# A change to a kernel

A Trainium2 kernel in raw Bass. Each change is traced through the code before it is run; then its result is given, and at the end why.

## The inputs

The reference program's inputs, by name, type and shape:

~~~text
L0_attn_x: float32 [8, 256, 128]
L0_attn_W_in: float32 [256, 128]
L0_attn_W_conv: float32 [128, 1, 4]
L0_attn_b_conv: float32 [128]
L0_attn_W_xproj: float32 [32, 128]
L0_attn_W_dt: float32 [128, 128]
L0_attn_b_dt: float32 [128]
L0_attn_A_log: float32 [128, 16]
L0_attn_ln_gamma: float32 [128]
L0_attn_ln_beta: float32 [128]
L0_attn_W_out: float32 [128, 128]
L0_attn_b_out: float32 [128]
L0_ffn_gate_w: float32 [8, 128]
L0_ffn_gate_up_w: float32 [8, 1024, 128]
L0_ffn_down_w: float32 [8, 128, 512]
~~~

## The kernel

This version passes the check below. Parts that the changes do not touch are left out, as marked.

~~~python
from contextlib import ExitStack
import concourse.bass as bass
from concourse import mybir
ALU = mybir.AluOpType
ACT = mybir.ActivationFunctionType
AX = mybir.AxisListType
F32 = mybir.dt.float32
F32R = mybir.dt.float32r
BF16 = mybir.dt.bfloat16
I32 = mybir.dt.int32
I16 = mybir.dt.int16
U32 = mybir.dt.uint32
P = 128
B, L, D = 8, 256, 128
T = B * L
C = T // P
GROUPS, GC = 4, C // 4
GT = GC * P
E, F, TOPK = 8, 512, 2
FC = F // P
J = TOPK * C
NT = (T * TOPK - E) // P + E
RING = 3
HEAD = 5
LOOPS = (NT - 1 - HEAD) // RING
GU = 2 * F
WCOLS = GU + FC * D
N = 16
TAPS = 4
PAD = TAPS
BLEN = L + PAD
EPS = 1e-5
BC_PARTS = 3
BCR = BC_PARTS * 2 * N
IN_BANK, Z_BANK, DT_BANK, BC_BANK, DECAY_BANK = 2, 4, 6, 7, 4
Y_BANK = (0, 1, 7, 6)
TURN_BANK = (0, 0, 0)
LOGITS_BANK = (2, 2, 2, 4)
ARRIVALS = 4
DVE_EXPERTS = (2, 3)
POOL_EXPERTS = tuple(e for e in range(E) if e not in DVE_EXPERTS)
ACT_GROUPS = 2
DVE_DELTAS = 3
SPARE_BANK = 5
LAG = 4
K_IOTA, K_TRI, K_CENTRE, K_IDENT = 0, P, 2 * P, 3 * P
K_TILE = 4 * P
K_BLOCK = K_TILE + C
K_P = K_BLOCK + J
K_SEL = K_P + 1
K_COLS = K_SEL + 2 * N
V_BCONV, V_BDT, V_GAMMA, V_BETA, V_CONV = 0, 1, 2, 3, 4
V_ALOG = V_CONV + TAPS
V_COLS = V_ALOG + N
M_INX, M_INZ, M_DT, M_OUT, M_BOUT, M_BC = 0, D, 2 * D, 3 * D, 4 * D, 5 * D
M_GATE = M_BC + BCR
M_COLS = M_GATE + E
assert GU == 2 * FC * D
assert HEAD + LOOPS * RING == NT - 1
def past(value):
    return not isinstance(value, int) or value > 0
def tile_steps(engine, step):
    for i in range(1, HEAD):
        step(i, i % RING)
    with engine.Fori(0, LOOPS) as m:
        for u in range(RING):
            step(m * RING + (HEAD + u), (HEAD + u) % RING)
    step(NT - 1, (NT - 1) % RING)
def macaron_block(nc, x_in, experts_in, consts_in, vectors_in, mats_in, out):
    with ExitStack() as ctx:
        def sb(name, shape, dt=F32):
            return ctx.enter_context(nc.sbuf_tensor(name, shape, dt))
        def sem(name):
            return ctx.enter_context(nc.semaphore(name))
        xn_dram = [nc.dram_tensor(f"xn_rows_{l}", (T, D), F32).ap() for l in range(2)]
        y_dram = [nc.dram_tensor(f"expert_rows_{l}", (TOPK * T, D), F32).ap() for l in range(2)]
        ps = ctx.enter_context(nc.psum_tensor("ps", [P, 8, 512], F32))
# ... lines 78 to 108 left out
        lg = sb("lg", [P, C, E])
        shared = sb("shared", [P, max(8 * GT, C * E * E + (T // GROUPS) * TOPK + 3 * J * NT // 2)])
        beats = shared[:, 0:C * E * E].rearrange("p (c e o) -> p c e o", c=C, e=E)
        rank = sb("rank", [P, C, E])
# ... lines 113 to 128 left out
        JP = J // GROUPS
# ... lines 130 to 156 left out
        ybuf = [rows.rearrange("p (k c d) -> p k c d", k=TOPK, c=GC) for rows in
                [ring_space[:, i * TOPK * GT:(i + 1) * TOPK * GT] for i in range(3)] + [gate[:, 0:TOPK * GT]]]
        arrival = [staging[:, 0, :], staging[:, 1, :], gate[:, 0:WCOLS],
                   hidden[:].rearrange("p r f -> p (r f)")]
        delta = xn[:].rearrange("p c d -> p (c d)")
        hc = shared[:, 0:4 * GT].rearrange("p (r t) -> p r t", r=4)
        silu = shared[:, 4 * GT:6 * GT].rearrange("p (r t) -> p r t", r=2)
        soft = shared[:, 0:4 * GT]
        c_row = shared[:, 4 * GT:8 * GT].rearrange("p (r t) -> p r t", r=4)
        bc = sb("bc", [P, T], BF16)
        bc_rest = hidden[0:2 * 2 * N, 2, :]
        rings = ring_space[:, 0:6 * GT].rearrange("p (r t) -> p r t", r=6)
        out_scaled = shared[:, 0:4 * GT].rearrange("p (q t) -> p q t", q=GROUPS)
        bx, hs = [rings[:, 0], rings[:, 1], gelu, hact], rings[:, 2:6]
        consts_in_s, vectors_in_s, mats_in_s = sem("consts_loaded"), sem("vectors_loaded"), sem("mats_loaded")
# ... lines 172 to 196 left out
        xz_done, silu_done, gate_ready = sem("xz_done"), sem("silu_done"), sem("gate_ready")
        proj_done, abs_done, exp_done, log_done = sem("proj_done"), sem("abs_done"), sem("exp_done"), sem("log_done")
        pos_done = sem("pos_done")
        dg_ready, bc_hi_done, bc_rest_done, bc_mid_done, bc_ready = (
            sem("dg_ready"), sem("bc_hi_done"), sem("bc_rest_done"), sem("bc_mid_done"), sem("bc_ready"))
        cb_added, decay_padded, delta_ready = sem("cb_added"), sem("decay_padded"), sem("delta_ready")
        pool_delta_ready, pool_dg_ready = sem("pool_delta_ready"), sem("pool_dg_ready")
        b_spread, c_spread, c_copied, decay_ready = sem("b_spread"), sem("c_spread"), sem("c_copied"), sem("decay_ready")
        bx_ready, h_ready, hc_ready, hc_summed = sem("bx_ready"), sem("h_ready"), sem("hc_ready"), sem("hc_summed")
# ... lines 206 to 209 left out
        def spread(ap, axis, shape):
            return ap.unsqueeze(axis).to_broadcast(shape)
        def batch_pair(q):
            return xnT[:, 2 * q:2 * q + 2, PAD:BLEN]
        def grp(g):
            return slice(g * GC, (g + 1) * GC)
        def wait_normalised(engine, s, g):
            if s == 2 and g >= ACT_GROUPS:
                engine.wait_ge(xn_last_ready, g - ACT_GROUPS + 1)
            else:
                engine.wait_ge(xn_ready, s * GROUPS + g + 1)
        def w_rest(engine, e, done):
            engine.wait_ge(w_hi_done, e + 1)
            come = arrival[e % ARRIVALS]
            engine.tensor_tensor(w_lo[:, e, :], come[:, 0:GU], w_hi[:, e, :].bitcast(F32), ALU.subtract)
            engine.tensor_tensor(w_down[:, e, :, 1, :], come[:, GU:WCOLS].rearrange("p (f d) -> p f d", f=FC),
                                 w_down[:, e, :, 0, :].bitcast(F32), ALU.subtract).then_inc(done, 1)
        block = ctx.enter_context(nc.Block())
        @block.sync
        def _(sp):
# ... lines 230 to 237 left out
            for l in range(2):
# ... lines 239 to 243 left out
                if l == 0:
                    for e in range(ARRIVALS, E):
                        before = e - ARRIVALS
                        sp.wait_ge(w_hi_done, before + 1)
                        if before in DVE_EXPERTS:
                            sp.wait_ge(w_lo_by_dve, DVE_EXPERTS.index(before) + 1)
                        else:
                            sp.wait_ge(w_lo_by_pool, POOL_EXPERTS.index(before) + 1)
                        sp.dma_start(arrival[e % ARRIVALS], experts_in[:, e, :]).then_inc(w_loaded[e % ARRIVALS], 16)
# ... lines 253 to 262 left out
        def _(pool):
            order = [0]
            def chain(ins):
                order[0] += 1
                ins.then_inc(pool_order, 1)
                pool.wait_ge(pool_order, order[0])
# ... lines 269 to 271 left out
            pool.memset(xnT[:, :, 0:PAD], 0.0).then_inc(xnT_padded, 1)
            chain(pool.memset(neg_half[:], -0.5))
            def rsqrt(s, g):
                v = grp(g)
                pool.wait_ge(var_ready, s * GROUPS + g + 1)
                pool.tensor_tensor(rstd[:, v], var_e[:, v], neg_half[:, v], ALU.pow).then_inc(rstd_ready, 1)
            def rsqrt_y(g):
                v = grp(g)
                pool.wait_ge(yvar_ready, g + 1)
                pool.tensor_tensor(yrstd[:, v], var_y[:, v], neg_half[:, v], ALU.pow).then_inc(yrstd_ready, 1)
            def ffn(l):
                t0 = l * NT
                def get(t):
                    r = t % RING
                    if t >= RING:
                        pool.wait_ge(x_turned, t0 + t - RING + 1)
                    pool.indirect_dma_start(
                        out=xg[:, r, :], out_offset=None, in_=xn_dram[l],
                        in_offset=bass.IndirectOffsetOnAxis(ap=get_i[:, t:t + 1].bitcast(U32), axis=0),
                        bounds_check=T - 1, oob_is_err=False).then_inc(gathered[r], 16)
                def put(t):
                    pool.wait_ge(y_ready, t0 + t + 1)
                    pool.indirect_dma_start(
                        out=y_dram[l], in_=ysb[:, t % RING, :], in_offset=None,
                        out_offset=bass.IndirectOffsetOnAxis(ap=put_i[:, t:t + 1].bitcast(U32), axis=0),
                        bounds_check=TOPK * T - 1, oob_is_err=False).then_inc(scattered[t % RING], 16)
# ... lines 298 to 309 left out
            def scale_experts(l, g):
                pool.wait_ge(y_loaded[g], 16 * TOPK * (l + 1))
                pool.tensor_tensor(ybuf[g][:, 1], ybuf[g][:, 1],
                                   spread(half_w[:, 1, grp(g)], 2, [P, GC, D]), ALU.mult).then_inc(y_scaled[1], 1)
            def mamba():
# ... lines 315 to 325 left out
                pool.wait_ge(cb_added, 1)
                for q in range(DVE_DELTAS, GROUPS):
                    cols = slice(q * GT, (q + 1) * GT)
                    pool.wait_ge(log_done, q + 1)
                    pool.wait_ge(pos_done, q + 1)
                    pool.tensor_tensor(delta[:, cols], delta[:, cols], soft[:, cols], ALU.add
                                       ).then_inc(pool_delta_ready, 1)
                    pool.wait_ge(pool_delta_ready, q - DVE_DELTAS + 1)
                    pool.tensor_tensor(gate[:, cols], gate[:, cols], delta[:, cols], ALU.mult).then_inc(pool_dg_ready, 1)
                    pool.wait_ge(pool_dg_ready, q - DVE_DELTAS + 1)
                def step(k, n, ring_new):
                    pool.wait_ge(h_ready, k + 1)
                    pool.wait_ge(c_copied, k + 1)
                    if not ring_new:
                        pool.wait_ge(hc_summed, k - 3)
                    pool.tensor_tensor(hc[:, n % 4, :], hs[:, n % 4, :], c_row[:, n % 4, :],
                                       ALU.mult).then_inc(hc_ready, 1)
# ... lines 343 to 361 left out
        def _(act):
            def copy_turned(s, g):
                act.wait_ge(xn_turned, s * GROUPS + g + 1)
                nc.scalar.copy(batch_pair(g), ps[:, TURN_BANK[s] + g % 2, :].rearrange("p (b t) -> p b t", b=2)
                               ).then_inc(xnT_ready, 1)
            order = [0]
            def normalise(g):
                act.wait_ge(shift_ready, g + 1)
                act.wait_ge(xn_stored[g], 16)
                for c in range(g * GC, (g + 1) * GC):
                    i = nc.scalar.activation(xn[:, c, :], x[:, c, :], ACT.Identity, bias=shift[:, c:c + 1],
                                             scale=rstd[:, c:c + 1])
                i.then_inc(xn_ready, 1)
            def scale_output(q):
                act.wait_ge(yrstd_ready, q + 1)
                act.wait_ge(out_done, q + 1)
                for c in range(GC):
                    i = nc.scalar.activation(out_scaled[:, q, c * P:(c + 1) * P], ps[:, 2 + q, c * P:(c + 1) * P],
                                             ACT.Copy, scale=yrstd[:, q * GC + c:q * GC + c + 1])
                i.then_inc(out_scaled_s, 1)
            def scale_experts(l, g):
                act.wait_ge(y_loaded[g], 16 * TOPK * (l + 1))
                for c in range(GC):
                    i = nc.scalar.activation(ybuf[g][:, 0, c, :], ybuf[g][:, 0, c, :], ACT.Copy,
                                             scale=half_w[:, 0, g * GC + c:g * GC + c + 1])
                i.then_inc(y_scaled[0], 1)
            def load_table(function, i):
                nc.scalar.activation(table_use[:, i:i + 1], consts[:, 0:1], function)
            def split_weights(e):
                act.wait_ge(w_loaded[e % ARRIVALS], 16 * (e // ARRIVALS + 1))
                come = arrival[e % ARRIVALS]
                nc.scalar.copy(w_hi[:, e, :], come[:, 0:GU])
                nc.scalar.copy(w_down[:, e, :, 0, :], come[:, GU:WCOLS].rearrange("p (f d) -> p f d", f=FC)
                               ).then_inc(w_hi_done, 1)
            def ffn(l):
# ... lines 397 to 400 left out
                def x_hi(t, r):
                    act.wait_ge(x_turned, t0 + t + 1)
                    if past(t0 + t - RING + 1):
                        act.wait_ge(up_done, t0 + t - RING + 1)
                    nc.scalar.copy(xT_hi[:, r, :], ps[:, 0, 0:P]).then_inc(xT_hi_done, 1)
                def act_gelu(t):
                    act.wait_ge(gate_done, t0 + t + 1)
                    if past(t0 + t):
                        act.wait_ge(hact_done, 2 * (t0 + t))
                    nc.scalar.activation(gelu, ps[:, 1, :], ACT.Gelu).then_inc(gelu_done, 1)
                def h_hi(t, r):
                    act.wait_ge(h_turned, t0 + t + 1)
                    if past(t0 + t - RING + 1):
                        act.wait_ge(down_done, t0 + t - RING + 1)
                    nc.scalar.copy(hT_hi[:, r, :], ps[:, 3, :]).then_inc(hT_hi_done, 1)
                def y_first(t):
                    act.wait_ge(down_done, t0 + t + 1)
                    if past(t0 + t):
                        act.wait_ge(y_ready, t0 + t)
                    nc.scalar.copy(ya[:], ps[:, 4, 0:D]).then_inc(ya_done, 1)
                def step(i, r):
                    if not (isinstance(i, int) and i == NT - 1):
                        x_hi(i + 1, (r + 1) % RING)
                    h_hi(i - 1, (r - 1) % RING)
                    act_gelu(i)
                    if not (isinstance(i, int) and i == 1):
                        y_first(i - 2)
                x_hi(0, 0)
                act_gelu(0)
                x_hi(1, 1)
                tile_steps(act, step)
                h_hi(NT - 1, (NT - 1) % RING)
                y_first(NT - 2)
                y_first(NT - 1)
            def mamba():
                def input_silu(q):
                    act.wait_ge(xz_done, q + 1)
                    if q >= 2:
                        act.wait_ge(gate_ready, q - 1)
                    nc.scalar.activation(silu[:, q % 2, :], ps[:, IN_BANK + q % 2, :], ACT.Silu,
                                         bias=vectors[:, V_BCONV:V_BCONV + 1]).then_inc(silu_done, 1)
                def split_bc(q):
                    cols = slice(q * GT, (q + 1) * GT)
                    act.wait_ge(proj_done, q + 1)
                    nc.scalar.copy(bc[0:BCR, cols], ps[0:BCR, BC_BANK, :]).then_inc(bc_hi_done, 1)
                    nc.scalar.activation(soft[:, cols], ps[:, DT_BANK, :], ACT.Abs,
                                         bias=vectors[:, V_BDT:V_BDT + 1]).then_inc(abs_done, 1)
                    act.wait_ge(bc_rest_done, q + 1)
                    nc.scalar.copy(bc[0:2 * 2 * N, cols], bc_rest).then_inc(bc_mid_done, 1)
                def exp_minus(cols, groups):
                    act.wait_ge(abs_done, groups)
                    nc.scalar.activation(soft[:, cols], soft[:, cols], ACT.Exp, scale=-1.0).then_inc(exp_done, 1)
                load_table(ACT.Silu, 0)
                for g in range(3):
                    scale_experts(0, g)
                for j in range(GROUPS + 2):
                    if j < GROUPS:
                        copy_turned(1, j)
                    if j + 3 < GROUPS:
                        scale_experts(0, j + 3)
                    if 1 <= j < GROUPS + 1:
                        input_silu(j - 1)
                    if j == GROUPS + 1:
                        exp_minus(slice(0, (GROUPS - 1) * GT), GROUPS - 1)
                    if j >= 2:
                        split_bc(j - 2)
                    if j == GROUPS:
                        load_table(ACT.Exp, 1)
                exp_minus(slice((GROUPS - 1) * GT, T), GROUPS)
                act.wait_ge(exp_done, 2)
                for q in range(GROUPS):
                    cols = slice(q * GT, (q + 1) * GT)
                    nc.scalar.activation(soft[:, cols], soft[:, cols], ACT.Ln, bias=1.0).then_inc(log_done, 1)
                def decay(q, n):
                    from_delta = delta[:, bass.ds(q * GT, GT)].rearrange("p (b t) -> p b t", b=2)[:, :, 1:L]
                    to = ps[:, DECAY_BANK + n % 2, :].rearrange("p (b t) -> p b t", b=2)[:, :, 1:L]
                    nc.scalar.activation(to, from_delta, ACT.Exp, scale=neg_a[:, n:n + 1]).then_inc(decay_ready, 1)
                def copy_c(k, n, first, ring_new):
                    act.wait_ge(c_spread, k + 1)
                    if not ring_new:
                        act.wait_ge(hc_ready, k - 3)
                    if not first:
                        act.wait_ge(h_ready, k)
                    nc.scalar.copy(c_row[:, n % 4, :], ps[:, 2 + n % 2, :]).then_inc(c_copied, 1)
                act.wait_ge(decay_padded, 1)
                act.wait_ge(delta_ready, 1)
                decay(0, 0)
                for n in range(N):
                    if n == N - 1:
                        act.wait_ge(delta_ready, DVE_DELTAS)
                        act.wait_ge(pool_delta_ready, GROUPS - DVE_DELTAS)
                    copy_c(n, n, n < 1, n < 4)
                    decay((n + 1) // N, (n + 1) % N)
                with act.Fori(1, GROUPS - 1) as q:
                    for n in range(N):
                        copy_c(q * N + n, n, False, False)
                        decay(q + (n + 1) // N, (n + 1) % N)
                for n in range(N):
                    copy_c((GROUPS - 1) * N + n, n, False, False)
                    if n + 1 < N:
                        decay(GROUPS - 1, n + 1)
            for g in range(GROUPS):
                copy_turned(0, g)
                if g:
                    split_weights(g - 1)
            for e in range(GROUPS - 1, E):
                split_weights(e)
            act.wait_ge(setup_mm, 1)
            nc.scalar.copy(conv_w[:].rearrange("p a b -> p (a b)"), ps[:, 5, :]).then_inc(setup_copied, 1)
            act.wait_ge(setup_mm, 2)
            nc.scalar.copy(out_w[:], ps[:, 6, 0:P]).then_inc(setup_copied, 1)
            nc.scalar.activation(neg_a[:], vectors[:, V_ALOG:V_ALOG + N], ACT.Exp).then_inc(act_order, 1)
            order[0] += 1
# ... lines 514 to 529 left out
        def _(pe):
            def keep_clock(n, bank=SPARE_BANK):
                for _ in range(n):
                    pe.matmul(ps[:, bank, :], ones_b[:], spread(ones_b[:], 1, [P, F // P, P]), start=True, stop=True)
            def turn_group(s, g):
                wait_normalised(pe, s, g)
                if g >= 2:
                    pe.wait_ge(xnT_ready, s * GROUPS + g - 1)
                for c in range(GC):
                    t = pe.transpose(ps[:, TURN_BANK[s] + g % 2, c * P:(c + 1) * P], xn[:, g * GC + c, :], ident)
                t.then_inc(xn_turned, 1)
            gu_hi, gu_lo = (w[:].rearrange("p e w -> p (e w)") for w in (w_hi, w_lo))
            dn_hi_lo = w_down[:].rearrange("p e f s d -> p (e f s d)")
            def split_product(acc, x_hi, x_lo, w_cols):
                pe.matmul(acc, x_hi, gu_hi[:, w_cols], start=True, stop=False)
                pe.matmul(acc, x_hi, gu_lo[:, w_cols], start=False, stop=False)
                return pe.matmul(acc, x_lo, gu_hi[:, w_cols], start=False, stop=True)
            def logits(l, g):
                pe.wait_ge(xnT_ready, 2 * l * GROUPS + g + 1)
                for c in range(GC):
                    at = 2 * g + c // 2, PAD + (c % 2) * P
                    m = pe.matmul(ps[:, LOGITS_BANK[g], (g * GC + c) * E:(g * GC + c + 1) * E],
                                  xnT[:, at[0], at[1]:at[1] + P], mats[:, M_GATE:M_GATE + E],
                                  start=True, stop=True)
                m.then_inc(logits_ready, 1)
# ... lines 555 to 569 left out
            def ffn(l):
                t0 = l * NT
                def turn_x(t, r, n):
                    pe.wait_ge(gathered[r], (l * (NT // RING) + n + 1) * 16)
                    if past(t0 + t):
                        pe.wait_ge(xT_ready, t0 + t)
                    pe.transpose(ps[:, 0, 0:P], xg[:, r, :], ident).then_inc(x_turned, 1)
                def gate_p(t, r):
                    pe.wait_ge(xT_ready, t0 + t + 1)
                    if past(t0 + t):
                        pe.wait_ge(gelu_done, t0 + t)
                    split_product(ps[:, 1, :], xT_hi[:, r, :], xT_lo[:, r, :],
                                  bass.ds(weights_at(r), F)).then_inc(gate_done, 1)
                def up_p(t, r):
                    if past(t0 + t):
                        pe.wait_ge(hact_done, 2 * (t0 + t))
                    split_product(ps[:, 2, :], xT_hi[:, r, :], xT_lo[:, r, :],
                                  bass.ds(weights_at(r) + F, F)).then_inc(up_done, 1)
                def turn_h(t):
                    if past(t0 + t):
                        pe.wait_ge(hT_ready, t0 + t)
                    for f in range(FC):
                        if f % 2 == 0:
                            pe.wait_ge(hact_done, 2 * (t0 + t) + f // 2 + 1)
                        m = pe.transpose(ps[:, 3, f * P:(f + 1) * P], hact[:, f * P:(f + 1) * P], ident)
                    m.then_inc(h_turned, 1)
                def down_p(t, r):
                    pe.wait_ge(hT_ready, t0 + t + 1)
                    if past(t0 + t):
                        pe.wait_ge(y_ready, t0 + t)
                    for f in range(FC):
                        w = weights_at(r) + 2 * f * D
                        pe.matmul(ps[:, 4, 0:2 * D], hT_hi[:, r, f * P:(f + 1) * P], dn_hi_lo[:, bass.ds(w, 2 * D)],
                                  start=(f == 0), stop=False, skip_group_check=True)
                        m = pe.matmul(ps[:, 4, 0:D], hT_lo[:, r, f * P:(f + 1) * P], dn_hi_lo[:, bass.ds(w, D)],
                                      start=False, stop=(f == FC - 1), skip_group_check=True)
                    m.then_inc(down_done, 1)
                def read_expert(t, r):
                    pe.reg_load(weights_reg[r], weights_i[0:1, bass.ds(t, 1)])
                def weights_at(r):
                    return pe.snap(weights_reg[r], min_val=0, max_val=(E - 1) * GU)
                pe.wait_ge(index_ready, l + 1)
                pe.wait_ge(w_lo_by_dve, len(DVE_EXPERTS))
                pe.wait_ge(w_lo_by_pool, len(POOL_EXPERTS))
                keep_clock(8)
                read_expert(0, 0)
                read_expert(1, 1)
# ... lines 617 to 620 left out
                def step(i, r):
                    after, before = (r + 1) % RING, (r + 1) % RING
                    if not (isinstance(i, int) and i == NT - 1):
                        n = (i + 1) // RING if isinstance(i, int) else turns_before(i, r)
                        turn_x(i + 1, after, n)
                    turn_h(i - 1)
                    gate_p(i, r)
                    up_p(i, r)
                    if not (isinstance(i, int) and i == 1):
                        down_p(i - 2, before)
                    if not (isinstance(i, int) and i == NT - 1):
                        read_expert(i + 1, after)
                def turns_before(i, r):
                    return loop_m[0] + (HEAD + (r - HEAD) % RING + 1) // RING
                loop_m = [None]
                for i in range(1, HEAD):
                    step(i, i % RING)
                with pe.Fori(0, LOOPS) as m:
                    loop_m[0] = m
                    for u in range(RING):
                        step(m * RING + (HEAD + u), (HEAD + u) % RING)
                step(NT - 1, (NT - 1) % RING)
                turn_h(NT - 1)
                down_p(NT - 2, (NT - 2) % RING)
                down_p(NT - 1, (NT - 1) % RING)
            def mamba():
                def through_w_in(q):
                    if q >= 2:
                        pe.wait_ge(gate_ready, q - 1)
                    pe.wait_ge(xnT_ready, GROUPS + q + 1)
                    for k in range(TAPS):
                        start = PAD - TAPS + 1 + k
                        pe.matmul(ps[:, IN_BANK + q % 2, :], conv_w[:, k, :], xnT[:, 2 * q:2 * q + 2, start:start + L],
                                  start=(k == 0), stop=(k == TAPS - 1))
                    pe.matmul(ps[:, Z_BANK + q % 2, :], mats[:, M_INZ:M_INZ + D], batch_pair(q),
                              start=True, stop=True).then_inc(xz_done, 1)
                def through_w_dt(q):
                    cols = slice(q * GT, (q + 1) * GT)
                    pe.wait_ge(gate_ready, q + 1)
                    if q:
                        pe.wait_ge(abs_done, q)
                        pe.wait_ge(pos_done, q)
                    pe.matmul(ps[0:BCR, BC_BANK, :], mats[:, M_BC:M_BC + BCR], gate[:, cols], start=True, stop=True)
                    pe.matmul(ps[:, DT_BANK, :], mats[:, M_DT:M_DT + D], gate[:, cols],
                              start=True, stop=True).then_inc(proj_done, 1)
                pe.wait_ge(x_moved, 1)
                keep_clock(7)
                for j in range(GROUPS + 2):
                    if 1 <= j < GROUPS + 1:
                        through_w_in(j - 1)
                    if j < GROUPS:
                        turn_group(1, j)
                    if j >= 2:
                        through_w_dt(j - 2)
                def spread_bc(q, n, first):
                    k = q * N + n
                    if not first:
                        pe.wait_ge(bx_ready, k - 1)
                    pe.matmul(ps[:, n % 2, :], sel_b[0:BCR, n:n + 1].to_broadcast([BCR, P]),
                              bc[0:BCR, bass.ds(q * GT, GT)], start=True, stop=True).then_inc(b_spread, 1)
                    if not first:
                        pe.wait_ge(c_copied, k - 1)
                    pe.matmul(ps[:, 2 + n % 2, :], sel_b[0:BCR, N + n:N + n + 1].to_broadcast([BCR, P]),
                              bc[0:BCR, bass.ds(q * GT, GT)], start=True, stop=True).then_inc(c_spread, 1)
                def sum_states(q, n, first):
                    k = q * N + n
                    pe.wait_ge(hc_ready, k + 1)
                    if n == 0 and not first:
                        pe.wait_ge(yT_ready, q)
                    pe.matmul(ps[:, 6, :], ident, hc[:, n % 4, :], start=(n == 0), stop=(n == N - 1)
                              ).then_inc(hc_summed, 1)
                pe.wait_ge(bc_ready, GROUPS)
                for n in range(LAG):
                    spread_bc(0, n, n < 2)
                for n in range(N):
                    sum_states(0, n, True)
                    spread_bc((n + LAG) // N, (n + LAG) % N, False)
                with pe.Fori(1, GROUPS - 1) as q:
                    for n in range(N):
                        sum_states(q, n, False)
                        spread_bc(q + (n + LAG) // N, (n + LAG) % N, False)
                def y_rows(q):
                    pe.wait_ge(yT_ready, q + 1)
                    for c in range(GC):
                        m = pe.transpose(ps[:, Y_BANK[q], c * P:(c + 1) * P], y_chunk(q, c), ident)
                    m.then_inc(y_turned, 1)
                def through_w_out(q):
                    for c in range(GC):
                        m = pe.matmul(ps[:, 2 + q, c * P:(c + 1) * P], y_chunk(q, c), out_w[:], start=True, stop=True)
                    m.then_inc(out_done, 1)
                def y_chunk(q, c):
                    return xnT[:, 2 * q + c // 2, PAD + (c % 2) * P:PAD + (c % 2 + 1) * P]
                for n in range(N):
                    if n == N - 1:
                        pe.wait_ge(bx_ready, GROUPS * N)
                        for q in range(GROUPS - 1):
                            y_rows(q)
                        pe.wait_ge(c_copied, GROUPS * N)
                        through_w_out(0)
                        through_w_out(1)
                    sum_states(GROUPS - 1, n, False)
                    if n + LAG < N:
                        spread_bc(GROUPS - 1, n + LAG, False)
                pe.wait_ge(h_ready, GROUPS * N)
                through_w_out(2)
                y_rows(GROUPS - 1)
                through_w_out(3)
                for g in range(GROUPS + 1):
                    if g < GROUPS:
                        turn_group(2, g)
                    if g:
                        logits(1, g - 1)
            weights_reg = [pe.alloc_register(f"weights_{r}") for r in range(RING)]
            pe.wait_ge(consts_in_s, 16)
            pe.wait_ge(xnT_padded, 1)
# ... lines 736 to 753 left out
        def _(dve):
            order = [0]
            def chain(ins):
                order[0] += 1
                ins.then_inc(dve_order, 1)
                dve.wait_ge(dve_order, order[0])
            def statistics(rows, g, ready_sem, var=var_e):
                for c in range(GC):
                    i = dve.bn_stats(stats[:, g * GC + c, :], rows(c))
                chain(i)
                for c in range(GC):
                    i = dve.bn_aggr(mv[:, g * GC + c, :], stats[:, g * GC + c, :])
                chain(i)
                dve.tensor_scalar(var[:, grp(g)], mv[:, grp(g), 1], EPS, None, ALU.add).then_inc(ready_sem, 1)
            def input_statistics(g):
                statistics(lambda c: x[:, g * GC + c, :], g, var_ready)
            def normalise(s, g):
                dve.wait_ge(rstd_ready, s * GROUPS + g + 1)
                if s:
                    dve.wait_ge(xn_stored[g], 16)
                for c in range(g * GC, (g + 1) * GC):
                    i = dve.tensor_scalar(xn[:, c, :], x[:, c, :], mv[:, c, 0:1], rstd[:, c:c + 1],
                                          ALU.subtract, ALU.mult)
                i.then_inc(xn_last_ready if s == 2 else xn_ready, 1)
            def mean_shift(g):
                dve.wait_ge(rstd_ready, 2 * GROUPS + g + 1)
                dve.scalar_tensor_tensor(out=shift[:, grp(g)], in0=mv[:, grp(g), 0], scalar=-1.0, in1=rstd[:, grp(g)],
                                         op0=ALU.mult, op1=ALU.mult).then_inc(shift_ready, 1)
            def route(l):
                for part in (slice(0, C - GC), slice(C - GC, C)):
                    n = part.stop - part.start
                    dve.wait_ge(logits_ready, l * GROUPS + part.stop // GC)
                    if part.start == 0:
                        dve.memset(shared[:, 0:C * E * E].rearrange("p (c o) -> p c o", c=C)[:, :, 0:E * E:E + 1], 0.0)
                    chain(dve.tensor_copy(lg[:, part, :].rearrange("p c e -> p (c e)"),
                                          ps[:, LOGITS_BANK[part.stop // GC - 1], part.start * E:part.stop * E]))
                    for e in range(E):
# ... lines 791 to 793 left out
                        if e < E - 1:
                            i = dve.tensor_tensor(beats[:, part, e, e + 1:E], lg[:, part, e + 1:E],
                                                  lg[:, part, e:e + 1].to_broadcast([P, n, E - 1 - e]), ALU.is_gt)
                    chain(i)
                    chain(dve.tensor_reduce(rank[:, part], beats[:, part], AX.X, ALU.add))
                dve.tensor_scalar(picked[:, 0:C, :], rank[:], 2.0, None, ALU.is_lt).then_inc(picked_ready, 1)
                dve.tensor_scalar(top[:, 0], rank[:], 0.0, None, ALU.is_equal)
                chain(dve.tensor_scalar(top[:, 1], rank[:], 1.0, None, ALU.is_equal))
                chain(dve.tensor_tensor(prod[:], top[:], spread(lg[:], 1, [P, TOPK, C, E]), ALU.mult))
                chain(dve.tensor_reduce(lsel[:], prod[:], AX.X, ALU.add))
                dve.tensor_tensor(ldiff[:], lsel[:, 1], lsel[:, 0], ALU.subtract).then_inc(ldiff_ready, 1)
                dve.wait_ge(prefix_ready, l + 1)
                counts = ps[:, 3, C * E:(C + 1) * E]
                chain(dve.tensor_tensor(over[:], spread(counts, 2, [P, E, C]),
                                        spread(consts[:, K_TILE:K_TILE + C], 1, [P, E, C]), ALU.is_gt))
                chain(dve.tensor_reduce(ntile[:], over[:], AX.X, ALU.add))
                chain(dve.tensor_tensor_scan(tile_end[:], ones_f[:], ntile[:], 0.0, ALU.mult, ALU.add))
                chain(dve.tensor_tensor(base[:], tile_end[:], ntile[:], ALU.subtract))
                chain(dve.scalar_tensor_tensor(out=slot[:], in0=spread(base[:], 1, [P, C, E]), scalar=float(P),
                                               in1=ps[:, 3, 0:C * E].rearrange("p (c e) -> p c e", e=E),
                                               op0=ALU.mult, op1=ALU.add))
                chain(dve.tensor_tensor(prod[:], top[:], spread(slot[:], 1, [P, TOPK, C, E]), ALU.mult))
                with nc.allow_low_precision(reason="one term of the sum is not 0, and it is a whole number"):
                    chain(dve.tensor_reduce(slot_i[:].rearrange("p (k c) -> p k c", k=TOPK), prod[:], AX.X, ALU.add))
                dve.tensor_scalar(slot_row[:], slot_i[:], P - 1, None, ALU.bitwise_and)
                chain(dve.tensor_scalar(slot_tile[:], slot_i[:], -P, None, ALU.bitwise_and))
                def blocks(ap, n):
                    return spread(ap.rearrange("p (g j) -> p g j", j=JP), 2, [P, GROUPS, n, JP])
                chain(dve.tensor_tensor(in_tile[:], spread(tile_x[:], 1, [P, GROUPS, NT, JP]), blocks(slot_tile[:], NT),
                                        ALU.is_equal))
                dve.tensor_tensor(ids_rhs[:, 0], in_tile[:], blocks(block_b[:], NT), ALU.mult)
                dve.tensor_scalar(ids_rhs[:, 1], in_tile[:], consts[:, K_P:K_P + 1], None, ALU.mult)
                for g in range(GROUPS):
                    if l or g >= 2:
                        dve.wait_ge(onehot_used, l * GROUPS + g - 1)
                    dve.tensor_tensor(in_row[:, g % 2], iota_x[:],
                                      spread(slot_row[:, g * JP:(g + 1) * JP], 1, [P, P, JP]),
                                      ALU.is_equal).then_inc(onehot_ready, 1)
                chain(dve.tensor_tensor(le_end[:], spread(consts[:, K_IOTA:K_IOTA + NT], 2, [P, NT, E]),
                                        spread(tile_end[:], 1, [P, NT, E]), ALU.is_ge))
                chain(dve.tensor_reduce(exp_f[:], le_end[:], AX.X, ALU.add))
                dve.tensor_scalar(weights_i[:], exp_f[:], float(E - 1), float(GU), ALU.min, ALU.mult)
                dve.wait_ge(e2_ready, l + 1)
                chain(dve.tensor_scalar(den[:], e2[:], 1.0, None, ALU.add))
                chain(dve.reciprocal(den[:], den[:]))
                dve.tensor_scalar(half_w[:, 0], den[:], 0.5, None, ALU.mult)
                chain(dve.tensor_tensor(half_w[:, 1], den[:], e2[:], ALU.mult))
                chain(dve.tensor_scalar(half_w[:, 1], half_w[:, 1], 0.5, None, ALU.mult))
                dve.wait_ge(onehot_used, (l + 1) * GROUPS)
                chain(dve.tensor_copy(ids[:], ps[:, 4, 0:NT]))
                chain(dve.scalar_tensor_tensor(out=put_f[:], in0=ids[:], scalar=float(P), in1=ps[:, 4, NT:2 * NT],
                                               op0=ALU.mult, op1=ALU.add))
                chain(dve.tensor_scalar(put_i[:], put_f[:], float((J + 1) * P), None, ALU.add))
                dve.tensor_scalar(get_i[:], put_i[:], T - 1, None, ALU.bitwise_and).then_inc(index_ready, 1)
            def ffn(l):
                t0 = l * NT
                def x_lo(t, r):
                    dve.wait_ge(xT_hi_done, t0 + t + 1)
                    if past(t0 + t - RING + 1):
                        dve.wait_ge(up_done, t0 + t - RING + 1)
                    dve.tensor_tensor(xT_lo[:, r, :], ps[:, 0, 0:P], xT_hi[:, r, :].bitcast(F32),
                                      ALU.subtract).then_inc(xT_ready, 1)
                def h_act(t):
                    dve.wait_ge(up_done, t0 + t + 1)
                    dve.wait_ge(gelu_done, t0 + t + 1)
                    if past(t0 + t):
                        dve.wait_ge(h_turned, t0 + t)
                    for half in (slice(0, F // 2), slice(F // 2, F)):
                        dve.tensor_tensor(hact[:, half], ps[:, 2, half], gelu[:, half], ALU.mult).then_inc(hact_done, 1)
                def h_lo(t, r):
                    dve.wait_ge(hT_hi_done, t0 + t + 1)
                    if past(t0 + t - RING + 1):
                        dve.wait_ge(down_done, t0 + t - RING + 1)
                    dve.tensor_tensor(hT_lo[:, r, :], ps[:, 3, :], hT_hi[:, r, :].bitcast(F32),
                                      ALU.subtract).then_inc(hT_ready, 1)
                def y_sum(t, r, n):
                    dve.wait_ge(ya_done, t0 + t + 1)
                    if past(l * (NT // RING) + n):
                        dve.wait_ge(scattered[r], (l * (NT // RING) + n) * 16)
                    dve.tensor_tensor(ysb[:, r, :], ps[:, 4, D:2 * D], ya[:], ALU.add).then_inc(y_ready, 1)
                def step(i, r, m=None):
                    if not (isinstance(i, int) and i == NT - 1):
                        x_lo(i + 1, (r + 1) % RING)
                    h_lo(i - 1, (r - 1) % RING)
                    h_act(i)
                    if not (isinstance(i, int) and i == 1):
                        n = (i - 2) // RING if m is None else m + (HEAD + (r - HEAD) % RING - 2) // RING
                        y_sum(i - 2, (r - 2) % RING, n)
                x_lo(0, 0)
                h_act(0)
                x_lo(1, 1)
                for i in range(1, HEAD):
                    step(i, i % RING)
                with dve.Fori(0, LOOPS) as m:
                    for u in range(RING):
                        step(m * RING + (HEAD + u), (HEAD + u) % RING, m)
                step(NT - 1, (NT - 1) % RING)
                h_lo(NT - 1, (NT - 1) % RING)
                y_sum(NT - 2, (NT - 2) % RING, (NT - 2) // RING)
                y_sum(NT - 1, (NT - 1) % RING, (NT - 1) // RING)
            def add_experts(l, g):
                for k in range(TOPK):
                    dve.wait_ge(y_scaled[k], l * GROUPS + g + 1)
                    i = dve.tensor_tensor(x[:, grp(g), :], x[:, grp(g), :], ybuf[g][:, k], ALU.add)
                    if k == 0:
                        chain(i)
                i.then_inc(x_moved, 1)
                dve.wait_ge(x_moved, l * GROUPS + g + 1)
            def mamba():
                def gate_product(q):
                    dve.wait_ge(silu_done, q + 1)
                    dve.tensor_tensor(gate[:, q * GT:(q + 1) * GT], ps[:, Z_BANK + q % 2, :], silu[:, q % 2, :],
                                      ALU.mult).then_inc(gate_ready, 1)
                def split_bc(q):
                    cols = slice(q * GT, (q + 1) * GT)
                    dve.wait_ge(bc_hi_done, q + 1)
                    if q:
                        dve.wait_ge(bc_ready, q)
                    dve.tensor_tensor(bc_rest, ps[0:2 * 2 * N, BC_BANK, :], bc[0:2 * 2 * N, cols],
                                      ALU.subtract).then_inc(bc_rest_done, 1)
                    dve.wait_ge(abs_done, q + 1)
                    dve.tensor_scalar(delta[:, cols], ps[:, DT_BANK, :], vectors[:, V_BDT:V_BDT + 1], 0.0,
                                      ALU.add, ALU.max).then_inc(pos_done, 1)
                    dve.wait_ge(bc_mid_done, q + 1)
                    dve.tensor_tensor(bc[0:2 * N, cols], bc_rest[0:2 * N, :], bc[0:2 * N, cols],
                                      ALU.subtract).then_inc(bc_ready, 1)
                for g in range(3):
                    add_experts(0, g)
                    if g == 1:
                        normalise(1, 0)
                    input_statistics(g)
                for j in range(GROUPS + 2):
                    if j + 1 < GROUPS:
                        normalise(1, j + 1)
                    if j + 3 < GROUPS:
                        add_experts(0, j + 3)
                        input_statistics(j + 3)
                    if 1 <= j < GROUPS + 1:
                        gate_product(j - 1)
                    if j == GROUPS:
                        dve.wait_ge(gate_ready, GROUPS)
                        for bank in range(2):
                            i = dve.memset(ps[:, DECAY_BANK + bank, 0:GT:L], 0.0)
                        i.then_inc(decay_padded, 1)
                    if j >= 2:
                        split_bc(j - 2)
                for q in range(DVE_DELTAS):
                    cols = slice(q * GT, (q + 1) * GT)
                    dve.wait_ge(log_done, q + 1)
                    dve.tensor_tensor(delta[:, cols], delta[:, cols], soft[:, cols], ALU.add).then_inc(delta_ready, 1)
                    dve.wait_ge(delta_ready, q + 1)
                    dve.tensor_tensor(gate[:, cols], gate[:, cols], delta[:, cols], ALU.mult).then_inc(dg_ready, 1)
                def y_add(q):
                    dve.wait_ge(hc_summed, (q + 1) * N)
                    at = xnT[:, bass.ds(q * 2, 2), PAD:BLEN]
                    dve.tensor_tensor(at, ps[:, 6, :].rearrange("p (b t) -> p b t", b=2), at,
                                      ALU.add).then_inc(yT_ready, 1)
                def b_times_input(q, n, ring_new=False):
                    dve.wait_ge(b_spread, q * N + n + 1)
                    if not ring_new:
                        dve.wait_ge(h_ready, q * N + n - 3)
                    dve.tensor_tensor(bx[n % 4], ps[:, n % 2, :], gate[:, bass.ds(q * GT, GT)],
                                      ALU.mult).then_inc(bx_ready, 1)
                def scan(q, n, first):
                    k = q * N + n
                    dve.wait_ge(bx_ready, k + 1)
                    dve.wait_ge(decay_ready, k + 1)
                    if not first:
                        dve.wait_ge(hc_ready, k - 3)
                    dve.tensor_tensor_scan(hs[:, n % 4, :], ps[:, DECAY_BANK + n % 2, :], bx[n % 4], 0.0,
                                           ALU.mult, ALU.add).then_inc(h_ready, 1)
                dve.wait_ge(dg_ready, 1)
                b_times_input(0, 0, True)
                for n in range(N):
                    if n == N - 1:
                        dve.wait_ge(dg_ready, DVE_DELTAS)
                        dve.wait_ge(pool_dg_ready, GROUPS - DVE_DELTAS)
                    b_times_input((n + 1) // N, (n + 1) % N, n + 1 < 4)
                    scan(0, n, n < 4)
                with dve.Fori(1, GROUPS - 1) as q:
                    for n in range(N):
                        b_times_input(q + (n + 1) // N, (n + 1) % N)
                        scan(q, n, False)
                        if n == 1:
                            y_add(q - 1)
                for n in range(N):
                    if n + 1 < N:
                        b_times_input(GROUPS - 1, n + 1)
                    scan(GROUPS - 1, n, False)
                    if n == 1:
                        y_add(GROUPS - 2)
                def y_statistics(q):
                    dve.wait_ge(y_turned, q + 1)
                    statistics(lambda c: ps[:, Y_BANK[q], c * P:(c + 1) * P], q, yvar_ready, var_y)
                def add_output(q):
                    dve.wait_ge(out_scaled_s, q + 1)
                    dve.tensor_tensor(x[:, grp(q), :].rearrange("p c d -> p (c d)"),
                                      x[:, grp(q), :].rearrange("p c d -> p (c d)"), out_scaled[:, q],
                                      ALU.add).then_inc(out_added, 1)
                    dve.wait_ge(out_added, q + 1)
                y_statistics(0)
                y_statistics(1)
                y_add(GROUPS - 1)
                y_statistics(2)
                y_statistics(3)
                dve.wait_ge(cb_added, 1)
                for q in range(GROUPS):
                    add_output(q)
                    input_statistics(q)
                    if 1 <= q <= ACT_GROUPS:
                        mean_shift(q - 1)
                for g in range(ACT_GROUPS, GROUPS):
                    normalise(2, g)
            dve.wait_ge(consts_in_s, 16)
            dve.tensor_copy(tri_b[:], consts[:, K_TRI:K_TRI + P])
            dve.tensor_copy(sel_b[:], consts[:, K_SEL:K_SEL + 2 * N])
            for g in range(GROUPS):
                dve.wait_ge(x_loaded[g], 16)
                input_statistics(g)
                if g:
# ... lines 1014 to 1037 left out
_INS = ["x_rows", "experts", "consts", "vectors", "mats"]
# ... lines 1039 to 1051 left out
def kernel(**inputs):
# ... lines 1053 to 1071 left out
    args = [nc.dram_tensor(f"in_{k}", arrays[k].shape, mybir.dt.from_np(arrays[k].dtype), kind="ExternalInput").ap()
            for k in _INS]
    args.append(nc.dram_tensor("out_rows", (P, C, D), F32, kind="ExternalOutput").ap())
# ... lines 1075 to 1078 left out
~~~

## The check

Each version is built for the chip and then run in the instruction-level simulator with its race detector on. The run must end, and the outputs must be finite and agree with the reference within bounds. A version can fail by a data race, a semaphore race, a deadlock, NaN or inf, wrong values, a read of memory that it has not written, or a refusal by the build. The simulator fills memory that was never written with NaN and refuses most reads of bytes that still belong to an earlier tile.

## Change 1, to the kernel above

~~~diff
--- before.py
+++ after.py
@@ -442,11 +442,13 @@
                 def split_bc(q):
                     cols = slice(q * GT, (q + 1) * GT)
                     act.wait_ge(proj_done, q + 1)
-                    nc.scalar.copy(bc[0:BCR, cols], ps[0:BCR, BC_BANK, :]).then_inc(bc_hi_done, 1)
+                    if q < GROUPS - 1:
+                        nc.scalar.copy(bc[0:BCR, cols], ps[0:BCR, BC_BANK, :]).then_inc(bc_hi_done, 1)
                     nc.scalar.activation(soft[:, cols], ps[:, DT_BANK, :], ACT.Abs,
                                          bias=vectors[:, V_BDT:V_BDT + 1]).then_inc(abs_done, 1)
-                    act.wait_ge(bc_rest_done, q + 1)
-                    nc.scalar.copy(bc[0:2 * 2 * N, cols], bc_rest).then_inc(bc_mid_done, 1)
+                    if q < GROUPS - 1:
+                        act.wait_ge(bc_rest_done, q + 1)
+                        nc.scalar.copy(bc[0:2 * 2 * N, cols], bc_rest).then_inc(bc_mid_done, 1)
                 def exp_minus(cols, groups):
                     act.wait_ge(abs_done, groups)
                     nc.scalar.activation(soft[:, cols], soft[:, cols], ACT.Exp, scale=-1.0).then_inc(exp_done, 1)
@@ -458,11 +460,13 @@
                         copy_turned(1, j)
                     if j + 3 < GROUPS:
                         scale_experts(0, j + 3)
+                    if j == GROUPS:
+                        split_bc(j - 2)
                     if 1 <= j < GROUPS + 1:
                         input_silu(j - 1)
                     if j == GROUPS + 1:
                         exp_minus(slice(0, (GROUPS - 1) * GT), GROUPS - 1)
-                    if j >= 2:
+                    if j >= 2 and j != GROUPS:
                         split_bc(j - 2)
                     if j == GROUPS:
                         load_table(ACT.Exp, 1)
@@ -665,13 +669,16 @@
                               start=True, stop=True).then_inc(proj_done, 1)
                 pe.wait_ge(x_moved, 1)
                 keep_clock(7)
-                for j in range(GROUPS + 2):
-                    if 1 <= j < GROUPS + 1:
+                for j in range(GROUPS + 1):
+                    if j == GROUPS:
+                        through_w_dt(j - 2)
+                    if j >= 1:
                         through_w_in(j - 1)
                     if j < GROUPS:
                         turn_group(1, j)
-                    if j >= 2:
+                    if 2 <= j < GROUPS:
                         through_w_dt(j - 2)
+                through_w_dt(GROUPS - 1)
                 def spread_bc(q, n, first):
                     k = q * N + n
                     if not first:
@@ -692,6 +699,7 @@
                 pe.wait_ge(bc_ready, GROUPS)
                 for n in range(LAG):
                     spread_bc(0, n, n < 2)
+                keep_clock(9, BC_BANK)
                 for n in range(N):
                     sum_states(0, n, True)
                     spread_bc((n + LAG) // N, (n + LAG) % N, False)
@@ -906,15 +914,23 @@
                                       ALU.mult).then_inc(gate_ready, 1)
                 def split_bc(q):
                     cols = slice(q * GT, (q + 1) * GT)
-                    dve.wait_ge(bc_hi_done, q + 1)
+                    if q == GROUPS - 1:
+                        dve.wait_ge(proj_done, q + 1)
+                        chain(dve.tensor_copy(bc[0:BCR, cols], ps[0:BCR, BC_BANK, :]))
+                    else:
+                        dve.wait_ge(bc_hi_done, q + 1)
                     if q:
                         dve.wait_ge(bc_ready, q)
                     dve.tensor_tensor(bc_rest, ps[0:2 * 2 * N, BC_BANK, :], bc[0:2 * 2 * N, cols],
                                       ALU.subtract).then_inc(bc_rest_done, 1)
+                    if q == GROUPS - 1:
+                        dve.wait_ge(bc_rest_done, q + 1)
+                        chain(dve.tensor_copy(bc[0:2 * 2 * N, cols], bc_rest))
                     dve.wait_ge(abs_done, q + 1)
                     dve.tensor_scalar(delta[:, cols], ps[:, DT_BANK, :], vectors[:, V_BDT:V_BDT + 1], 0.0,
                                       ALU.add, ALU.max).then_inc(pos_done, 1)
-                    dve.wait_ge(bc_mid_done, q + 1)
+                    if q < GROUPS - 1:
+                        dve.wait_ge(bc_mid_done, q + 1)
                     dve.tensor_tensor(bc[0:2 * N, cols], bc_rest[0:2 * N, :], bc[0:2 * N, cols],
                                       ALU.subtract).then_inc(bc_ready, 1)
                 for g in range(3):
@@ -928,6 +944,8 @@
                     if j + 3 < GROUPS:
                         add_experts(0, j + 3)
                         input_statistics(j + 3)
+                    if j == GROUPS:
+                        split_bc(j - 2)
                     if 1 <= j < GROUPS + 1:
                         gate_product(j - 1)
                     if j == GROUPS:
@@ -935,12 +953,14 @@
                         for bank in range(2):
                             i = dve.memset(ps[:, DECAY_BANK + bank, 0:GT:L], 0.0)
                         i.then_inc(decay_padded, 1)
-                    if j >= 2:
+                    if j >= 2 and j != GROUPS:
                         split_bc(j - 2)
-                for q in range(DVE_DELTAS):
+                def add_delta(q):
                     cols = slice(q * GT, (q + 1) * GT)
                     dve.wait_ge(log_done, q + 1)
                     dve.tensor_tensor(delta[:, cols], delta[:, cols], soft[:, cols], ALU.add).then_inc(delta_ready, 1)
+                def gate_delta(q):
+                    cols = slice(q * GT, (q + 1) * GT)
                     dve.wait_ge(delta_ready, q + 1)
                     dve.tensor_tensor(gate[:, cols], gate[:, cols], delta[:, cols], ALU.mult).then_inc(dg_ready, 1)
                 def y_add(q):
@@ -962,6 +982,8 @@
                         dve.wait_ge(hc_ready, k - 3)
                     dve.tensor_tensor_scan(hs[:, n % 4, :], ps[:, DECAY_BANK + n % 2, :], bx[n % 4], 0.0,
                                            ALU.mult, ALU.add).then_inc(h_ready, 1)
+                add_delta(0)
+                gate_delta(0)
                 dve.wait_ge(dg_ready, 1)
                 b_times_input(0, 0, True)
                 for n in range(N):
@@ -970,6 +992,10 @@
                         dve.wait_ge(pool_dg_ready, GROUPS - DVE_DELTAS)
                     b_times_input((n + 1) // N, (n + 1) % N, n + 1 < 4)
                     scan(0, n, n < 4)
+                    if n + 1 < DVE_DELTAS:
+                        add_delta(n + 1)
+                    if n % 4 == 3 and n // 4 + 1 < DVE_DELTAS:
+                        gate_delta(n // 4 + 1)
                 with dve.Fori(1, GROUPS - 1) as q:
                     for n in range(N):
                         b_times_input(q + (n + 1) // N, (n + 1) % N)
~~~

### Trace

1. Hunks in order.
 - ACT `split_bc`: the bank 7 to `bc` copy (`bc_hi_done`) and the `bc_rest` copy (`bc_mid_done`) run only for q = 0..2; `Abs` to `soft` stays for all q.
 - ACT loop: at j = 4 `split_bc(2)` moves ahead of `input_silu(3)`.
 - PE loop: at j = 4 `through_w_dt(2)` moves ahead of `through_w_in(3)`; `through_w_dt(3)` follows the loop.
 - PE: `keep_clock(9, BC_BANK)` writes bank 7 after four `spread_bc`.
 - DVE `split_bc(3)`: two chained `tensor_copy` replace ACT's copies; `bc_mid_done` is waited only for q < 3.
 - DVE loop: `split_bc(2)` precedes `gate_product(3)`.
 - DVE: the delta loop becomes `add_delta` and `gate_delta`; group 0 runs before the scan, groups 1 and 2 inside the first scan loop (`delta_ready`, `dg_ready`, `soft`, `delta`, `gate`).

2. Semaphore totals. ACT now raises `bc_hi_done` and `bc_mid_done` to 3, and the printed DVE waits reach 3. `bc_rest_done` still gets 4 from DVE: ACT waits for 1..3, DVE for 4. `abs_done`, `pos_done`, `bc_ready` and `proj_done` still reach 4. Parts of Pool's `mamba` are left out, so a further waiter there cannot be ruled on.

3. Do the three reordered queues form a cycle at j = 4?
 - PE `through_w_dt(2)` waits `gate_ready` 3, `abs_done` 2, `pos_done` 2. DVE at j = 3 runs `gate_product(2)`, then `split_bc(1)`, and ACT at j = 3 runs `input_silu(2)`, then `split_bc(1)`. None of these needs `through_w_in(3)`.
 - `proj_done` becomes 3. ACT `split_bc(2)` copies (`bc_hi_done` 3), DVE writes `bc_rest` (`bc_rest_done` 3), ACT copies (`bc_mid_done` 3), DVE raises `bc_ready` to 3.
 - PE meanwhile runs `through_w_in(3)` after `gate_ready` 2 and `xnT_ready` 8; the latter comes from `copy_turned(1, 3)`, ahead in ACT's queue. `xz_done` 4 frees `input_silu(3)`, then `gate_product(3)` gives `gate_ready` 4.
 - `through_w_dt(3)` needs `gate_ready` 4, `abs_done` 3, `pos_done` 3, all reached. There is no cycle.

4. Early trips keep the old order: j = 2 gives w_in(1), turn 2, w_dt(0); j = 3 gives w_in(2), turn 3, w_dt(1). Every group appears once in each queue. `split_bc` runs at j = 2, 3, 4, 5 for q = 0..3.

5. Can PE overwrite bank 7 or 6 under a reader? For q = 3, `pe.wait_ge(abs_done, q)` follows ACT's bank 7 copy and bank 6 `Abs` of group 2. `pe.wait_ge(pos_done, q)` follows DVE's bank 7 subtraction and its bank 6 read. The Trainium skill's TensorE page gives ACT and DVE as strict FIFO, so these counts cover the earlier reads. `through_w_in(3)` writes banks 3 and 5, whose last readers, silu(1) and gate_product(1), are behind `gate_ready` 2. `decay_padded`'s memset of banks 4 and 5 still follows `dve.wait_ge(gate_ready, GROUPS)`.

6. Writing `delta` for group 2 earlier touches `xn` group 2. It follows `proj_done` 3, raised by a matmul behind `turn_group(1, 2)` on PE. The Trainium skill's PSUM page says MATMULs complete in program order, and the transposes are such instructions, so their reads are over.

7. DVE `split_bc(3)`, by hand. `proj_done` 4 precedes the copy of 96 partitions of bank 7 to `bc[0:96, 1536:2048]`, and `chain` waits for it. Is it legal? VectorE may read fp32 PSUM, and the bf16 output is in SBUF. ACT at that time reads bank 6, a different bank.
 - The wait `bc_ready` 3 protects `bc_rest` from group 2's subtraction; ACT's group 2 read of it is behind `bc_mid_done` 3.
 - The subtraction reads `bc` rows 0..63 as hi. `dve.wait_ge(bc_rest_done, q + 1)` at 4 precedes the copy of the rest to those rows, closing both the write-after-read and the read of `bc_rest`. That copy is chained before the last subtraction of rows 0..31.
 - The three parts are lo in rows 0..31, mid in 32..63, hi in 64..95, as for the other groups. Nothing is lost by dropping `bc_mid_done`.

8. Does `chain`'s count stay right? `order[0]` grows by two in straight-line Python, outside any `Fori`, and each `dve_order` increment is waited for at once. Later `statistics` calls continue the count.

9. ACT functions: `split_bc(2)` uses Copy and Abs before `load_table(ACT.Exp, 1)`, which still follows `input_silu(3)`. The Trainium skill's ScalarE page calls copy and abs filler present in every set. `exp_minus` over groups 0..2 waits `abs_done` 3, already queued.

10. `keep_clock(9, BC_BANK)`: is bank 7 free? PE passed `bc_ready` 4, raised after DVE's last bank 7 read; ACT's last one reached DVE through `bc_hi_done` 3. The output is 4 × 128 = 512 fp32, one bank. Bank 5, the default, would have met `decay`; bank 7 does not. The next printed use is `y_rows(2)`, on PE itself with new transposes. `sum_states` uses bank 6, and a `first_mm` clear is confined to its own bank. The matmuls wait for nothing, so they only delay PE.

11. The sharpest question: `hc` and `soft` are both `shared[:, 0:4 * GT]`, so `hc[:, r]` is `soft` group r. Does Pool overwrite soft 1 or 2 before the delayed `add_delta`?
 - DVE's sequence: add_delta(0), gate_delta(0), b(0,0); n = 0: b(0,1), scan 0, add_delta(1); n = 1: b(0,2), scan 1, add_delta(2); n = 2: b(0,3), scan 2.
 - Pool step 0 waits `h_ready` 1 and writes group 0, already consumed behind `delta_ready` 1. Step 1 waits `h_ready` 2, raised by scan 1, behind add_delta(1). Step 2 waits `h_ready` 3, raised by scan 2, behind add_delta(2). DVE is FIFO and each next operation starts after the pipe drains, so the reads are over.
 - Step 3 writes group 3, which Pool itself consumed, waiting `pool_delta_ready` 1 before its steps.
 This closes with no trip to spare.

12. Does `add_delta(q)` see `delta`? It waits `log_done` q + 1. That follows `exp_done` 2, `abs_done` 4, `proj_done` 4 and, through `through_w_dt(3)`, `pos_done` 3, covering groups 0..2. ACT issues all four Ln before `decay(0, 0)`, so waiting for `log_done` 2 or 3 inside the scan loop blocks nobody.

13. Consumers of the late values. ACT's `decay(0, n)` reads group 0 only, after `delta_ready` 1. Group 1 is first read at n = 15, after `delta_ready` 3 and `pool_delta_ready` 1. `gate_delta(1)` runs at n = 3, `gate_delta(2)` at n = 7, and n = 11 gives 3, excluded. `b_times_input(1, 0)` at n = 15 follows `dg_ready` 3. `gate_delta` waits `delta_ready` 2 and 3 after the count is already bound for 3; all increments come from DVE in order, so no foreign increment can meet a wait.

14. Does the scan pipeline still start? PE's spread for n = 3 needs `bx_ready` 2 and `c_copied` 2. DVE gives b(0,0), b(0,1), scan 0; ACT gives copy_c 0, decay 1, and copy_c 1 after `h_ready` 1. These precede `keep_clock`, so none depends on it.

15. Weighing: no fault was found on the printed lines. The riskiest new access is `add_delta(1)` and `add_delta(2)` reading `soft` while Pool writes `hc` over it; `pool.wait_ge(h_ready, k + 1)` closes it. Next is DVE's own split of group 3, closed by `chain` and `bc_rest_done`. The forecast is that the check passes.

Verdict before the run: it passes the check (chance of passing: 90 in 100).

### Result

The version passed the check.

## Why change 1 passed

A near version failed with a data race:

~~~text
RaceCondition: Single-core race (core 0)
WRITE(shared) without proper synchronization with prior op READ(shared) which is DVE instruction #418, but this WRITE is only synchronized with DVE instructions through #417.
Prior Instruction I-4468 : DVE TensorTensor wait:S[log_done]>=2 out=[dt.float32@xn_set+512:[[2048, 128], [1, 512]]] in=[dt.float32@xn_set+512:[[2048, 128], [1, 512]], dt.float32@shared_set+512:[[4096, 128], [1, 512]]] op=AluOpType.add  update:S[delta_ready]++1
[cut]
~~~

From that version to this one:

~~~diff
--- before.py
+++ after.py
@@ -993,6 +993,6 @@
                     b_times_input((n + 1) // N, (n + 1) % N, n + 1 < 4)
                     scan(0, n, n < 4)
-                    if n % 4 == 1 and n // 4 + 1 < DVE_DELTAS:
-                        add_delta(n // 4 + 1)
+                    if n + 1 < DVE_DELTAS:
+                        add_delta(n + 1)
                     if n % 4 == 3 and n // 4 + 1 < DVE_DELTAS:
                         gate_delta(n // 4 + 1)
~~~

The weak place is one memory under two names: `soft = shared[:, 0:4 * GT]` and `hc = shared[:, 0:4 * GT]` regrouped, so `hc[:, r]` is `soft` group r. Pool's step k writes `hc[:, n % 4, :]` after `pool.wait_ge(h_ready, k + 1)`. The rule, from the code: DVE must read `soft` group q before it issues `scan(0, q, ...)`, because that scan raises `h_ready` to q + 1 and DVE keeps queue order.

Here `if n + 1 < DVE_DELTAS: add_delta(n + 1)` puts group 1 after scan 0 and before scan 1, and group 2 after scan 1 and before scan 2. Each count Pool waits for then covers the read.

The near version used `n % 4 == 1`: group 1 came after scan 1 (n = 1), group 2 after scan 5. The message names the read: `wait:S[log_done]>=2` and `shared_set+512` are `add_delta(1)`, DVE #418. The write is synchronized only through #417, likely scan 1, which raises `h_ready` to 2. The writing instruction is cut; it is likely Pool's step 1. Group 2 broke the same rule by the code; the message does not report it.

In the kernel before the change, the whole `for q in range(DVE_DELTAS)` loop stood ahead of the first scan.

On a chip. No chip run of this version is shown, and a pass in the simulator leaves that open.

The trace in hindsight. Step 11 decided it: it found the `hc`/`soft` alias, ran n = 0 to 2, and closed it "with no trip to spare"; the near version moved group 1 one place later and raced. One false step: 11 says "each next operation starts after the pipe drains", but the Trainium skill's VectorE page says a next op that is not held starts earlier. What holds is the in-order queue and the later scan's completion increment. Step 11 also rests on left-out Pool lines for the order of its steps. Step 2 left unseen Pool waiters open; the pass settles that in the simulator, where nothing hung.

To carry over. When a compute read is moved into a loop where a later compute instruction of the same engine raises the semaphore that lets another engine overwrite that memory under another name, check for each trip that the read is issued before the instruction whose increment releases the overwriting write.
